# A change to a kernel

A Trainium2 kernel in raw Bass. Each change is traced through the code before it is run; then its result is given, and at the end why.

## The inputs

From the reference program:

~~~python
kernel_name = 'mk_vit_tower_d2_tok_img768_r4_4e2b5f'
~~~

The reference program's inputs, by name, type and shape:

~~~text
x: float32 [64, 3, 84, 84]
L0_tok_conv_w: float32 [192, 3, 16, 16]
L0_tok_conv_b: float32 [192]
L0_tok_pos_table: float32 [1024, 192]
L0_attn_Wk: float32 [192, 768]
L0_attn_Wv: float32 [192, 768]
L0_attn_Wq: float32 [4, 192, 768]
L0_attn_Wt: float32 [4, 64, 64]
L0_attn_bt: float32 [4, 64]
L0_attn_gt: float32 [4, 64]
L0_attn_betat: float32 [4, 64]
L0_attn_Wf: float32 [3072, 768]
L0_attn_bf: float32 [768]
L0_attn_gf: float32 [768]
L0_attn_betaf: float32 [768]
L0_attn_Wo: float32 [768, 192]
L0_attn_bo: float32 [192]
L0_ffn_ln1_g: float32 [192]
L0_ffn_ln1_b: float32 [192]
L0_ffn_qkv_w: float32 [576, 192]
L0_ffn_proj_w: float32 [192, 192]
L0_ffn_proj_b: float32 [192]
L0_ffn_ln2_g: float32 [192]
L0_ffn_ln2_b: float32 [192]
L0_ffn_gate_w: float32 [8, 192]
L0_ffn_gate_b: float32 [8]
L0_ffn_w1: float32 [8, 768, 192]
L0_ffn_b1: float32 [8, 768]
L0_ffn_w2: float32 [8, 192, 768]
L0_ffn_b2: float32 [8, 192]
L1_attn_W_attn: float32 [192, 576]
L1_attn_b_attn: float32 [576]
L1_attn_W_proj: float32 [192, 192]
L1_attn_b_proj: float32 [192]
L1_ffn_Wqkv: float32 [192, 576]
L1_ffn_Wproj: float32 [192, 192]
L1_ffn_Wrouter: float32 [192, 8]
L1_ffn_W1: float32 [8, 192, 768]
L1_ffn_W2: float32 [8, 768, 192]
L1_ffn_ln1_g: float32 [192]
L1_ffn_ln1_b: float32 [192]
L1_ffn_ln2_g: float32 [192]
L1_ffn_ln2_b: float32 [192]
~~~

## The kernel

This version passes the check below. Parts that the changes do not touch are left out, as marked.

~~~python
from contextlib import ExitStack
import concourse.bass as bass
import concourse.mybir as mybir
import numpy as np
from concourse.alu_op_type import AluOpType as ALU
ACT = mybir.ActivationFunctionType
AX = mybir.AxisListType
F32 = mybir.dt.float32
IMAGES, PATCHES, PITCH = 64, 25, 32
PER_TILE = 128 // PITCH
TILES = IMAGES // PER_TILE
GROUPS = 4
GT = TILES // GROUPS
GI = GT * PER_TILE
TOK = GI * PATCHES
PAD = GI * PITCH
D, FC = 192, 96
KC = D // FC
PATCH_K = 3 * 16 * 16
PK = PATCH_K // 128
EPS = 1e-5
LH, LD, LG = 12, 64, 4
INNER = LH * LD
PAIRS = LH // 2
CHUNKS = PAIRS * LG
WM = INNER // 128
QQ = LG * PATCHES
NORM_EPS = 1e-6 * float(np.sqrt(2 * LD))
H, HD = 12, 16
HPC = FC // HD
HQ = 128 // 32
HC = H // HQ
E, FF = 8, 768
FM = FF // 128
RING = 8
assert (E * FM) % RING == 0
def load_shapes():
    shapes = {
        "patches": [TILES, 128, PATCH_K], "conv_w": [128, PK * D], "conv_b": [1, D], "pos": [128, D],
        "wk": [FC, KC * INNER], "wv": [FC, KC * INNER], "wqT": [128, CHUNKS * D], "wt2": [128, LG * 128],
        "bt2": [128, LG], "gt2": [128, LG], "betat2": [128, LG],
        "wf": [WM, 128, CHUNKS * 128], "bf": [128, WM], "gf": [128, WM], "betaf": [128, WM],
        "wo": [128, WM * D], "bo": [1, D],
        "ident": [128, 128], "center": [128, 128], "mean768": [128, 128], "key_sum": [128, 128],
        "var_pick": [128, CHUNKS * 2 * CHUNKS], "rstd_pick": [FC, CHUNKS * 128],
        "slot_mask": [128, 2 * 2], "v_mask": [128, 2 * 128],
        "head_mask": [FC, HPC], "causal": [128, PATCHES], "before": [128, E * E],
    }
    for a in ("a0", "a1", "a2"):
        shapes |= {f"{a}_qkv": [FC, KC * 3 * D], f"{a}_proj": [128, HC * D]}
    shapes |= {"a0_projb": [1, D], "a1_projb": [1, D], "a1_qkb": [FC, 2 * KC], "a1_vb": [1, D]}
    for m in ("m0", "m1"):
        shapes |= {f"{m}_ln1": [FC, 2 * KC], f"{m}_ln2": [FC, 2 * KC], f"{m}_gate": [FC, KC * E],
                   f"{m}_w1": [FC, KC * E * FF], f"{m}_w2": [128, E * FM * D]}
    shapes |= {"m0_gateb": [1, E], "m0_b1": [128, E * FM], "m0_b2": [E, D]}
    return shapes
def build(nc, dram, out, stages=7):
    ctx = ExitStack()
    with ctx:
        def sem(name):
            return ctx.enter_context(nc.semaphore(name))
        def sb(name, shape, scope=ctx):
            return scope.enter_context(nc.sbuf_tensor(name, shape, F32))
        bank = [ctx.enter_context(nc.psum_tensor(f"bank{k}", [128, 512], F32)) for k in range(2)]
        psum_s = ctx.enter_context(nc.psum_tensor("psum_s", [128, H, 128], F32))
        psum_o = ctx.enter_context(nc.psum_tensor("psum_o", [128, H, 128], F32))
        s_flat = psum_s[:, :, :].rearrange("p h f -> p (h f)")
        o_flat = psum_o[:, :, :].rearrange("p h f -> p (h f)")
        PB = [bank[0][:, :], bank[1][:, :]] + [s_flat[:, 512 * k:512 * k + 512] for k in range(3)] \
            + [o_flat[:, 512 * k:512 * k + 512] for k in range(3)]
        hid = sb("hid", [128, TILES, D])
# ... lines 72 to 79 left out
        junk = sb("junk", [128, 1])
        pool_junk = sb("pool_junk", [128, 1])
        xn = sb("xn", [128, GT, D])
        xT = sb("xT", [FC, KC, PAD])
# ... lines 84 to 125 left out
        lin.close()
        late = ExitStack()
        xres = sb("xres", [128, TILES, D], late)
        w1 = sb("w1_sb", [FC, KC, E, FF], late)
        w2 = sb("w2_sb", [128, E, FM, D], late)
        gate_w = sb("gate_w_sb", [FC, 2, KC, E], late)
        gate_b = sb("gate_b_sb", [128, E], late)
        bias1 = sb("b1_sb", [128, E * FM], late)
        bias2 = sb("b2_sb", [E, D], late)
        before = sb("before_sb", [128, E, E], late)
# ... lines 136 to 142 left out
        ln_cols = sb("ln_cols", [FC, 4, 2, KC], late)
# ... lines 144 to 152 left out
        ssum = sb("ssum", [128, 2, H], late)
        srec = sb("srec", [128, 2, H], late)
        aoT = sb("aoT", [128, HC, 128], late)
        he = sb("he", [128, RING, GI, PITCH], late)
        lg = sb("lg", [128, GT, E], late)
        gtr = sb("gtr", [128, GT, E, E], late)
        eqr = sb("eqr", [128, GT, E, E], late)
        rank = sb("rank", [128, GT, E], late)
        picked = sb("picked", [128, GT, E], late)
        lmax = sb("lmax", [128, GT], late)
        lexp = sb("lexp", [128, GT, E], late)
        lsum = sb("lsum", [128, GT], late)
        lrec = sb("lrec", [128, GT], late)
        cw = sb("cw", [128, GT, E], late)
        cwT = sb("cwT", [E, PAD], late)
        late.close()
        ATT = [dict(double=True, causal=False, ln=0), dict(double=False, causal=True, ln=None),
               dict(double=True, causal=False, ln=2)]
        MOE = [dict(ln=1, biased=True), dict(ln=3, biased=False)]
# ... lines 172 to 192 left out
        fused_done, z_ready, z_added, hid_done = map(sem, ("fused_done", "z_ready", "z_added", "hid_done"))
        late_in, late_fill = sem("late_in"), sem("late_fill")
        a2_in = sem("a2_in")
        w_in = [sem(f"w_in{e}") for e in range(E)]
        att_all = {n: sem(f"a_{n}") for n in (
            "xTp", "xTs", "q_p", "q_sb", "k_p", "k_sb", "v_p", "v_sb", "kx", "s_p", "shifted",
            "exp_done", "norm", "p_t", "o_p", "oT_sb", "y_p", "y_done")}
        moe_all = {n: sem(f"m_{n}") for n in (
            "xTp", "xTs", "g_p", "shifted", "exp_done", "cw_ready", "cwT_p", "cwT_sb", "h_p", "h_act", "chain",
            "done")}
        AS = [att_all | {n: sem(f"a{a}_{n}") for n in ("ln", "rs", "chain")} for a in range(3)]
        MS = [moe_all | {n: sem(f"m{m}_{n}") for n in ("ln", "rs", "y_p", "y_acc")} for m in range(2)]
        out_sem = sem("out_sem")
        class Chain:
            def __init__(self, eng, counter, i, per):
                self.eng, self.counter, self.base, self.per, self.n = eng, counter, i * per, per, 0
            def step(self, ins):
                ins.then_inc(self.counter, 1)
                self.n += 1
            def wait(self):
                self.eng.wait_ge(self.counter, self.base + self.n)
            def end(self):
                assert self.n == self.per, (self.n, self.per)
        def row(name, parts, size):
            a = dram[name]
            return bass.AP(a.tensor, 0, [[0, parts], [1, size]])
        def compact(view):
            return view.rearrange("p (b q) -> p b q", q=PITCH)[:, :, 0:PATCHES]
        def front_dve(dve, i, S, src, double):
            rounds = 2 if double else 1
            ch = Chain(dve, S["ln"], i, 4 * rounds)
            for r in range(rounds):
                tiles = src if r == 0 else xres
                if r:
                    ch.wait()
                    dve.memset(junk[:, :], 0.0)
                for t in range(GT):
                    last = dve.bn_stats(stats[:, t, :], tiles[:, bass.ds(i * GT + t, 1), :])
                ch.step(last)
                ch.wait()
                dve.memset(junk[:, :], 0.0)
                for t in range(GT):
                    last = dve.bn_aggr(mv[:, t, :], stats[:, t, :])
                ch.step(last)
                ch.wait()
                ch.step(dve.tensor_scalar(ve[:, :], mv[:, :, 1], EPS, None, ALU.add))
                dve.wait_ge(S["rs"], i * rounds + r + 1)
                for t in range(GT):
                    dst = xres[:, bass.ds(i * GT + t, 1), :] if r + 1 < rounds else xn[:, t, :]
                    last = dve.tensor_scalar(dst, tiles[:, bass.ds(i * GT + t, 1), :], mv[:, t, 0:1],
                                             rstd[:, t:t + 1], ALU.subtract, ALU.mult)
                ch.step(last)
            ch.end()
        def front_pool(pool, i, S, double):
            rounds = 2 if double else 1
            for r in range(rounds):
                pool.wait_ge(S["ln"], i * (4 * rounds) + 4 * r + 3)
                pool.tensor_tensor(rstd[:, :], ve[:, :], half[:, :], ALU.pow).then_inc(S["rs"], 1)
        def front_pe(pe, i, S, double, banks=(0, 1)):
            per = 8 if double else 4
            pe.wait_ge(S["ln"], i * per + per)
            for t in range(GT):
                for k in range(KC):
                    last = pe.transpose(PB[banks[k]][0:FC, 128 * t:128 * t + 128], xn[:, t, FC * k:FC * k + FC],
                                        ident[:, :])
            last.then_inc(S["xTp"], 1)
        def front_act(act, v, S, ln, banks=(0, 1), xT=xT):
            act.wait_ge(S["xTp"], v + 1)
            for k in range(KC):
                if ln is None:
                    last = act.activation(xT[:, k, :], PB[banks[k]][0:FC, :], ACT.Copy)
                else:
                    last = act.activation(xT[:, k, :], PB[banks[k]][0:FC, :], ACT.Identity,
                                          scale=ln_cols[:, ln, 0, k:k + 1], bias=ln_cols[:, ln, 1, k:k + 1])
                last.then_inc(S["xTs"], 1)
        TAIL = dict(mean=1, center=2, square=3, var=6, std=7, rec=8, scale=9, gelu=11, out=19)
        FRONT = 3
        LAG = LG + 1
        LIN_STEPS = CHUNKS + LAG + 2
        def wait_scores(eng, n):
            for b2 in range(2):
                eng.wait_ge(s_ready[b2], n)
        def lin_passes(eng, body):
            body(0, False, True)
            with eng.Fori(1, GROUPS - 1) as i:
                body(i, True, True)
            body(GROUPS - 1, True, False)
        PLACES = {(0, 0): ["front"], (1, 0): ["transpose"], (1, 1): ["q"], (1, 2): ["v"], (1, 3): ["k", "kx0", "kx1"],
                  (2, 0): ["s0"], (2, 1): ["p0"], (2, 2): ["o0"], (2, 3): ["y0"], (2, 4): ["o1", "kx2", "kx3"], (2, 5): ["y1"],
                  (3, 0): ["s1"], (3, 1): ["p1"], (3, 2): ["o2"], (3, 3): ["y2"], (3, 4): ["o3"], (3, 5): ["y3"]}
        JOB_E = E // 2
        GATE_EXP = (0, 3)
        NEXT_FRONT = (7, 2)
        def passes(eng, run):
            run(0, 0, 1, (0, 1, 1), None, (0, 1))
            with eng.Fori(1, GROUPS - 1) as i:
                run(0, i, i * 2, (0, i + 1, i * 2), (1, i - 1, i * 2 + 1), (0, i + 1))
            run(0, GROUPS - 1, 6, (2, 0, 6), (1, 2, 7), (1, 0))
            run(1, 0, 8, (2, 1, 8), (1, 3, 9), (1, 1))
            with eng.Fori(1, GROUPS - 1) as i:
                run(1, i, i + 9, (2, i + 1, i + 9), None, (1, i + 1))
            run(1, GROUPS - 1, 12, None, None, None)
        def first_job(v):
            return isinstance(v, int) and v == 0
        def job_steps(step, eng, job1, job2, e, m):
            job = job1 if e < JOB_E else job2
            if job is not None:
                for name in PLACES.get((e % JOB_E, m), []):
                    step(eng, *job, name)
        def whole_job(step, eng, job):
            for names in PLACES.values():
                for name in names:
                    step(eng, *job, name)
        def stage_done(n):
            return [(emb_free, TILES + 2), (hid_done, TILES), (moe_all["done"], 2 * GROUPS)][n]
        block = ctx.enter_context(nc.Block())
        @block.sync
        def _(sp):
# ... lines 311 to 313 left out
            def load_patches(i, t):
                sp.dma_start(patch_t[:, t, :, :].rearrange("p k n -> p (k n)"),
                             dram["patches"][bass.ds(i * GT + t, 1), :, :].rearrange("o p n -> p (o n)"))\
                  .then_inc(patch_in[t], 16)
# ... lines 318 to 332 left out
            if stages >= 3:
# ... lines 334 to 345 left out
                sp.dma_start(causal[:, :], dram["causal"][:, :]).then_inc(late_in, 16)
                sp.dma_start(before[:, :, :].rearrange("p a b -> p (a b)"), dram["before"][:, :]).then_inc(late_in, 16)
                sp.dma_start(gate_b[:, :], row("m0_gateb", 128, E)).then_inc(late_in, 16)
                sp.dma_start(bias1[:, :], dram["m0_b1"][:, :]).then_inc(late_in, 16)
                sp.dma_start(bias2[:, :], dram["m0_b2"][:, :]).then_inc(late_in, 16)
                def load_expert(n, e):
                    sp.dma_start(w1[:, :, e, :], dram[f"m{n}_w1"].rearrange("p (k e n) -> p k e n", k=KC, e=E)[:, :, e, :])\
                      .then_inc(w_in[e], 16)
                    sp.dma_start(w2[:, e, :, :].rearrange("p m n -> p (m n)"), dram[f"m{n}_w2"][:, FM * D * e:FM * D * e + FM * D])\
                      .then_inc(w_in[e], 16)
                for e in range(E):
                    load_expert(0, e)
                sp.wait_ge(att_all["y_done"], 5 * GT)
                sp.dma_start(qkv_w[0][:, :, :].rearrange("p k n -> p (k n)"), dram["a2_qkv"][:, :]).then_inc(a2_in, 16)
                sp.dma_start(proj_w[0][:, :, :].rearrange("p k n -> p (k n)"), dram["a2_proj"][:, :]).then_inc(a2_in, 16)
                for e in range(E):
                    sp.wait_ge(MS[0]["y_p"], (GROUPS - 1) * (E + 1) + e + 2)
                    load_expert(1, e)
            if stages < 3:
                sp.wait_ge(*stage_done(stages - 1))
                for t in range(TILES):
                    sp.dma_start(out[t, :, :], hid[:, t, :]).then_inc(out_sem, 16)
                sp.wait_ge(out_sem, 16 * TILES)
            else:
# ... lines 370 to 375 left out
        def _(pool):
            if stages >= 2:
                pool.wait_ge(fills, 3)
                pool.memset(kpos[:, :, :, :], 0.0).then_inc(lin_fill, 1)
                pool.memset(kneg[:, :, :, :], 0.0).then_inc(lin_fill, 1)
                def lin_dup(i, tail):
                    pool.wait_ge(lfront["xTs"], i * 2 + 2)
                    if tail:
                        pool.wait_ge(z_ready, i * GT)
                    pool.tensor_tensor(pool_junk[:, :], half[:, 0:1], half[:, 0:1], ALU.mult)
                    for k in range(KC):
                        pool.tensor_copy(xdup[:, k, :, :, :], xT[:, k, :].rearrange("p (b t) -> p b t", t=PITCH).unsqueeze(2)
                                         .to_broadcast([FC, GI, 2, PITCH])).then_inc(xdup_done, 1)
                def lin_pool(i, tail, front):
                    lin_dup(i, tail)
                    if front:
                        front_pool(pool, i + 1, lfront, False)
                front_pool(pool, 0, lfront, False)
                lin_passes(pool, lin_pool)
            def job_pool(pool, n, g, v, name):
                if name == "front":
                    front_pool(pool, g, AS[n], ATT[n]["double"])
            def pass_pool(n, i, jobs, job1, job2, nxt):
                for e in range(E):
                    for m in range(FM):
                        job_steps(job_pool, pool, job1, job2, e, m)
                        if (e, m) == NEXT_FRONT and nxt is not None:
                            front_pool(pool, nxt[1], MS[nxt[0]], False)
            if stages >= 3:
                pool.wait_ge(*stage_done(1))
                pool.memset(pr[:, :, :, :], 0.0).then_inc(late_fill, 1)
                pool.memset(pT[:, :, :], 0.0).then_inc(late_fill, 1)
                pool.memset(vt[:, :, :, :], 0.0).then_inc(late_fill, 1)
                pool.memset(he[:, :, :, PATCHES:PITCH], 0.0).then_inc(late_fill, 1)
                whole_job(job_pool, pool, (0, 0, 0))
                front_pool(pool, 0, MS[0], False)
                passes(pool, pass_pool)
        @block.scalar
        def _(act):
# ... lines 415 to 526 left out
            def job_act(act, n, g, v, name):
                S = att_all
# ... lines 529 to 550 left out
                if name[0] == "o":
                    t = int(name[1])
                    if not (t == 0 and first_job(v)):
                        act.wait_ge(S["y_p"], v * GT + t)
                    act.wait_ge(S["o_p"], v * GT + t + 1)
                    act.activation(aoT[:, :, :].rearrange("p c n -> p (c n)"), PB[6 + t % 2][:, 0:HC * 128], ACT.Copy)\
                       .then_inc(S["oT_sb"], 1)
            def pass_act(n, i, jobs, job1, job2, nxt):
                S, L = MS[n], MOE[n]
                ny = E + L["biased"]
                v = i + GROUPS * n
                for e in range(E):
                    for m in range(FM):
                        k = e * FM + m
                        if (e, m) == (1, 1) and L["biased"]:
                            act.wait_ge(S["cwT_p"], i + 1)
                            act.activation(cwT[:, :], PB[6][0:E, :], ACT.Copy).then_inc(S["cwT_sb"], 1)
                        act.wait_ge(S["h_p"], v * (E * FM) + k + 1)
                        if k >= RING:
                            old = (k - RING) // FM
                            act.wait_ge(S["y_p"], i * ny + old + 1 + L["biased"])
                        act.activation(he[:, k % RING, :, 0:PATCHES],
                                       PB[k % 2][:, 0:TOK].rearrange("p (b q) -> p b q", q=PATCHES), ACT.Gelu,
                                       bias=bias1[:, k:k + 1] if L["biased"] else 0.0).then_inc(S["h_act"], 1)
                        if (e, m) == GATE_EXP:
                            act.wait_ge(S["shifted"], v + 1)
                            act.activation(lexp[:, :, :], lexp[:, :, :], ACT.Exp).then_inc(S["exp_done"], 1)
                        job_steps(job_act, act, job1, job2, e, m)
                if nxt is not None:
                    front_act(act, nxt[1] + GROUPS * nxt[0], MS[nxt[0]], MOE[nxt[0]]["ln"])
            if stages >= 3:
                act.wait_ge(*stage_done(1))
                act.wait_ge(late_in, 16 * LATE_LOADS)
                act.wait_ge(late_fill, 4)
                whole_job(job_act, act, (0, 0, 0))
                front_act(act, 0, MS[0], MOE[0]["ln"])
                passes(act, pass_act)
            if stages < 2:
                act.wait_ge(ident_in, 16)
        @block.vector
        def _(dve):
# ... lines 592 to 664 left out
            def job_dve(dve, n, g, v, name):
                S, L = AS[n], ATT[n]
                base = xres if L["double"] else hid
                if name == "front":
                    if not first_job(v):
                        dve.wait_ge(S["y_done"], v * GT)
                    if n == 1:
                        dve.wait_ge(moe_all["done"], g + 1)
                    dve.memset(junk[:, :], 0.0)
                    front_dve(dve, g, S, hid, L["double"])
                if name == "v":
                    for j in range(2):
                        dve.wait_ge(S["v_p"], v * 2 + j + 1)
# ... lines 678 to 737 left out
                if name[0] == "y":
# ... lines 739 to 742 left out
                    if n < 2:
                        ch.step(last)
                        ch.wait()
                        last = dve.tensor_tensor(tile, tile, proj_b[n][:, :].unsqueeze(1), ALU.add)
                    last.then_inc(S["y_done"], 1)
            def pass_dve(n, i, jobs, job1, job2, nxt):
                S, L = MS[n], MOE[n]
                ny = E + L["biased"]
                v = i + GROUPS * n
                ch = Chain(dve, S["chain"], v, 10)
                dve.wait_ge(S["g_p"], v + 1)
                logits = PB[7][:, 0:GT * E].rearrange("p (t e) -> p t e", e=E)
                if L["biased"]:
# ... lines 756 to 771 left out
                ch.step(dve.tensor_tensor(gtr[:, :, :, :], gtr[:, :, :, :], eqr[:, :, :, :], ALU.add))
                ch.wait()
                ch.step(dve.tensor_reduce(rank[:, :, :], gtr[:, :, :, :], AX.X, ALU.add))
                ch.wait()
                dve.wait_ge(S["exp_done"], v + 1)
                ch.step(dve.scalar_tensor_tensor(picked[:, :, :], rank[:, :, :], 1.5, lexp[:, :, :], ALU.is_lt, ALU.mult))
                ch.wait()
                ch.step(dve.tensor_reduce(lsum[:, :], picked[:, :, :], AX.X, ALU.add))
                ch.wait()
                ch.step(dve.reciprocal(lrec[:, :], lsum[:, :]))
                ch.wait()
                dve.tensor_tensor(cw[:, :, :], picked[:, :, :], lrec[:, :].unsqueeze(2).to_broadcast([128, GT, E]), ALU.mult)\
                   .then_inc(S["cw_ready"], 1)
                dve.wait_ge(S["cw_ready"], v + 1)
                ch.end()
                def add(e):
                    q = e + L["biased"]
                    dve.wait_ge(S["y_p"], i * ny + q + 1)
                    if q >= 1:
                        dve.wait_ge(S["y_acc"], i * ny + q)
                    for t in range(GT):
                        tile = xres[:, bass.ds(i * GT + t, 1), :]
                        part = PB[2 + t // 2][:, D * (t % 2):D * (t % 2) + D].unsqueeze(1)
                        if e < 0:
                            last = dve.tensor_tensor(tile, tile, part, ALU.add)
                        else:
                            last = dve.scalar_tensor_tensor(tile, part, cw[:, t, e:e + 1], tile, ALU.mult, ALU.add)
                    last.then_inc(S["y_acc"], 1)
                for e in range(E):
                    for m in range(FM):
                        job_steps(job_dve, dve, job1, job2, e, m)
                        if (e, m) == NEXT_FRONT and nxt is not None:
                            dve.wait_ge(att_all["y_done"], (job1[2] + 1) * GT)
                            dve.memset(junk[:, :], 0.0)
                            front_dve(dve, nxt[1], MS[nxt[0]], xres, False)
                        if m == 1 and e >= 1:
                            if e == 1 and L["biased"]:
                                add(-1)
                            add(e - 1)
                add(E - 1)
                dve.wait_ge(S["y_acc"], i * ny + ny)
                for t in range(GT):
                    tile = hid[:, bass.ds(i * GT + t, 1), :]
                    last = dve.tensor_tensor(tile, tile, xres[:, bass.ds(i * GT + t, 1), :], ALU.add)
                last.then_inc(S["done"], 1)
            if stages >= 3:
                dve.wait_ge(*stage_done(1))
                dve.wait_ge(late_in, 16 * LATE_LOADS)
                dve.wait_ge(late_fill, 4)
                whole_job(job_dve, dve, (0, 0, 0))
                dve.wait_ge(att_all["y_done"], GT)
                front_dve(dve, 0, MS[0], xres, False)
                passes(dve, pass_dve)
        @block.tensor
        def _(pe):
            pe.wait_ge(conv_in, 48)
# ... lines 828 to 978 left out
            def job_pe(pe, n, g, v, name):
                S = att_all
# ... lines 981 to 1043 left out
            def pass_pe(n, i, jobs, job1, job2, nxt):
                S, L = MS[n], MOE[n]
                ny = E + L["biased"]
                v = i + GROUPS * n
                pe.wait_ge(S["xTs"], v * 2 + 2)
                pe.wait_ge(att_all["oT_sb"], jobs * GT)
                for t in range(GT):
                    for k in range(KC):
                        last = pe.matmul(PB[7][:, E * t:E * t + E], xT[:, k, 128 * t:128 * t + 128], gate_w[:, n, k, :],
                                         start=(k == 0), stop=(k == KC - 1))
                last.then_inc(S["g_p"], 1)
                def second(e):
# ... lines 1056 to 1058 left out
                    else:
                        pe.wait_ge(S["cw_ready"], v + 1)
                    if e >= 0:
                        pe.wait_ge(S["h_act"], v * (E * FM) + e * FM + FM)
                    for t in range(GT):
                        dst = PB[2 + t // 2][:, D * (t % 2):D * (t % 2) + D]
                        if e < 0:
                            last = pe.matmul(dst, cwT[:, 128 * t:128 * t + 128], bias2[:, :], start=True, stop=True)
                            continue
                        for m in range(FM):
                            tok = he[:, (e * FM + m) % RING, PER_TILE * t:PER_TILE * t + PER_TILE, :]
                            last = pe.matmul(dst, tok, w2[:, e, m, :], start=(m == 0), stop=(m == FM - 1))
                    last.then_inc(S["y_p"], 1)
                for e in range(E):
                    pe.wait_ge(w_in[e], 32 * (n + 1))
                    for m in range(FM):
                        k2 = e * FM + m
                        if k2 >= 2:
                            pe.wait_ge(S["h_act"], v * (E * FM) + k2 - 1)
                        for k in range(KC):
                            last = pe.matmul(PB[k2 % 2][:, 0:TOK], w1[:, k, e, 128 * m:128 * m + 128], compact(xT[:, k, :]),
                                             start=(k == 0), stop=(k == KC - 1))
                        last.then_inc(S["h_p"], 1)
                        if (e, m) == (1, 0) and L["biased"]:
                            pe.wait_ge(S["cw_ready"], v + 1)
                            for t in range(GT):
                                last = pe.transpose(PB[6][0:E, 128 * t:128 * t + 128], cw[:, t, :], ident[:, :])
# ... lines 1086 to 1096 left out
            if stages >= 3:
                pe.wait_ge(*stage_done(1))
                pe.wait_ge(late_in, 16 * LATE_LOADS)
                pe.wait_ge(late_fill, 4)
                whole_job(job_pe, pe, (0, 0, 0))
                front_pe(pe, 0, MS[0], False)
                passes(pe, pass_pe)
LIN_LOADS = 17
LATE_LOADS = 20
def layout(x):
    def chunks(w, size):
        return w.reshape(w.shape[0] // size, size, -1).transpose(1, 0, 2).reshape(size, -1)
    def cols(v, size):
        return v.reshape(-1, size).T
    zeros = np.zeros
    f4 = np.float32
# ... lines 1113 to 1157 left out
    after = np.arange(PATCHES)[None] > np.arange(PITCH)[:, None]
    a["causal"] = np.tile(np.where(after, f4(-1e30), f4(0)), (PER_TILE, 1))
    a["before"] = np.tile((np.arange(E)[None] < np.arange(E)[:, None]).astype(f4).reshape(1, -1), (128, 1))
    def spread(w):
        padded = zeros((H, 32, D), f4)
        padded[:, :HD] = w.reshape(H, HD, D)
        return chunks(padded.reshape(H * 32, D), 128)
# ... lines 1165 to 1173 left out
    w1 = {"m0": x["L0_ffn_w1"].transpose(2, 0, 1), "m1": x["L1_ffn_W1"].transpose(1, 0, 2)}
    w2 = {"m0": x["L0_ffn_w2"].transpose(0, 2, 1), "m1": x["L1_ffn_W2"]}
# ... lines 1176 to 1181 left out
def program(nc, stages=7):
    dram = {n: nc.dram_tensor(n, tuple(s), F32, kind="ExternalInput").ap() for n, s in load_shapes().items()}
    out = nc.dram_tensor("out", (TILES, 128, D), F32, kind="ExternalOutput").ap()
    build(nc, dram, out, stages)
# ... lines 1186 to 1196 left out
~~~

## The check

Each version is built for the chip and then run in the instruction-level simulator with its race detector on. The run must end, and the outputs must be finite and agree with the reference within bounds. A version can fail by a data race, a semaphore race, a deadlock, NaN or inf, wrong values, a read of memory that it has not written, or a refusal by the build. The simulator fills memory that was never written with NaN and refuses most reads of bytes that still belong to an earlier tile. The race detector takes semaphore waits and drains, with what follows from them, as order. Queue order serves between TensorE's matmuls and transposes, except in the row-tile case below; on another engine it does not order a compute instruction's write after an earlier compute instruction's read, whatever the distance. It also counts as data races, when nothing orders them, two engines on one PSUM bank and 32-partition quadrant, reads included; two matmuls from different row tiles of one tiling mode into one bank and quadrant; and two Pool instructions in which different Q7 cores both read or both write the same 16 partitions, the cores being counted from each operand's start partition. A wait on an engine's compute instruction covers its earlier compute instructions. Most reads of SBUF or PSUM bytes last written under another tensor's name are refused, padding included.

## Change 1, to the kernel above

~~~diff
--- before.py
+++ after.py
@@ -6,6 +6,7 @@
 ACT = mybir.ActivationFunctionType
 AX = mybir.AxisListType
 F32 = mybir.dt.float32
+F16 = mybir.dt.float16
 IMAGES, PATCHES, PITCH = 64, 25, 32
 PER_TILE = 128 // PITCH
 TILES = IMAGES // PER_TILE
@@ -32,6 +33,8 @@
 HC = H // HQ
 E, FF = 8, 768
 FM = FF // 128
+W_SCALE = 1024.0
+UNITS = 2 * E
 RING = 8
 assert (E * FM) % RING == 0
 def load_shapes():
@@ -59,8 +62,8 @@
     with ctx:
         def sem(name):
             return ctx.enter_context(nc.semaphore(name))
-        def sb(name, shape, scope=ctx):
-            return scope.enter_context(nc.sbuf_tensor(name, shape, F32))
+        def sb(name, shape, scope=ctx, dtype=F32):
+            return scope.enter_context(nc.sbuf_tensor(name, shape, dtype))
         bank = [ctx.enter_context(nc.psum_tensor(f"bank{k}", [128, 512], F32)) for k in range(2)]
         psum_s = ctx.enter_context(nc.psum_tensor("psum_s", [128, H, 128], F32))
         psum_o = ctx.enter_context(nc.psum_tensor("psum_o", [128, H, 128], F32))
@@ -126,8 +129,11 @@
         lin.close()
         late = ExitStack()
         xres = sb("xres", [128, TILES, D], late)
-        w1 = sb("w1_sb", [FC, KC, E, FF], late)
-        w2 = sb("w2_sb", [128, E, FM, D], late)
+        w1 = [sb(f"w1_{half_name}", [FC, KC, E, FF], late, F16) for half_name in ("high", "low")]
+        w2 = [sb(f"w2_{half_name}", [128, E, FM, D], late, F16) for half_name in ("high", "low")]
+        arrival = sb("arrival", [128, KC * FF], late)
+        xh = [sb(f"x_{half_name}", [FC, KC, PAD], late, F16) for half_name in ("high", "low")]
+        gelu_out = sb("gelu_out", [128, 3, TOK], late)
         gate_w = sb("gate_w_sb", [FC, 2, KC, E], late)
         gate_b = sb("gate_b_sb", [128, E], late)
         bias1 = sb("b1_sb", [128, E * FM], late)
@@ -153,7 +159,7 @@
         ssum = sb("ssum", [128, 2, H], late)
         srec = sb("srec", [128, 2, H], late)
         aoT = sb("aoT", [128, HC, 128], late)
-        he = sb("he", [128, RING, GI, PITCH], late)
+        he = [sb(f"he_{half_name}", [128, RING, GI, PITCH], late, F16) for half_name in ("high", "low")]
         lg = sb("lg", [128, GT, E], late)
         gtr = sb("gtr", [128, GT, E, E], late)
         eqr = sb("eqr", [128, GT, E, E], late)
@@ -164,6 +170,7 @@
         lsum = sb("lsum", [128, GT], late)
         lrec = sb("lrec", [128, GT], late)
         cw = sb("cw", [128, GT, E], late)
+        cw_y = sb("cw_y", [128, GT, E], late)
         cwT = sb("cwT", [E, PAD], late)
         late.close()
         ATT = [dict(double=True, causal=False, ln=0), dict(double=False, causal=True, ln=None),
@@ -193,13 +200,13 @@
         fused_done, z_ready, z_added, hid_done = map(sem, ("fused_done", "z_ready", "z_added", "hid_done"))
         late_in, late_fill = sem("late_in"), sem("late_fill")
         a2_in = sem("a2_in")
-        w_in = [sem(f"w_in{e}") for e in range(E)]
+        unit_in, unit_high, unit_low = sem("unit_in"), sem("unit_high"), sem("unit_low")
         att_all = {n: sem(f"a_{n}") for n in (
             "xTp", "xTs", "q_p", "q_sb", "k_p", "k_sb", "v_p", "v_sb", "kx", "s_p", "shifted",
             "exp_done", "norm", "p_t", "o_p", "oT_sb", "y_p", "y_done")}
         moe_all = {n: sem(f"m_{n}") for n in (
-            "xTp", "xTs", "g_p", "shifted", "exp_done", "cw_ready", "cwT_p", "cwT_sb", "h_p", "h_act", "chain",
-            "done")}
+            "xTp", "xTs", "g_p", "shifted", "exp_done", "cw_ready", "cwT_p", "cwT_sb", "h_p", "h_act", "h_low", "chain",
+            "done", "x_high", "x_low")}
         AS = [att_all | {n: sem(f"a{a}_{n}") for n in ("ln", "rs", "chain")} for a in range(3)]
         MS = [moe_all | {n: sem(f"m{m}_{n}") for n in ("ln", "rs", "y_p", "y_acc")} for m in range(2)]
         out_sem = sem("out_sem")
@@ -283,6 +290,7 @@
         JOB_E = E // 2
         GATE_EXP = (0, 3)
         NEXT_FRONT = (7, 2)
+        HALVES = ((0, 0), (0, 1), (1, 0))
         def passes(eng, run):
             run(0, 0, 1, (0, 1, 1), None, (0, 1))
             with eng.Fori(1, GROUPS - 1) as i:
@@ -292,6 +300,25 @@
             with eng.Fori(1, GROUPS - 1) as i:
                 run(1, i, i + 9, (2, i + 1, i + 9), None, (1, i + 1))
             run(1, GROUPS - 1, 12, None, None, None)
+        def unit(u):
+            e = u // 2
+            if u % 2 == 0:
+                return arrival[0:FC, 0:KC * FF].rearrange("p (k n) -> p k n", k=KC), [w[:, :, e, :] for w in w1]
+            return arrival[:, 0:FM * D].rearrange("p (m n) -> p m n", n=D), [w[:, e, :, :] for w in w2]
+        def units_after(n, i, e, m):
+            first_pass = isinstance(i, int) and (n, i) == (0, 0)
+            last_pass = isinstance(i, int) and (n, i) == (0, GROUPS - 1)
+            next_pass = isinstance(i, int) and (n, i) == (1, 0)
+            at = {2: 0, 4: 1}.get(m)
+            if at is None:
+                return []
+            if first_pass and e < JOB_E:
+                return [(0, UNITS // 2 + 2 * e + at)]
+            if last_pass and e >= 1:
+                return [(1, 2 * (e - 1) + at)]
+            if next_pass and e == 0:
+                return [(1, UNITS - 2 + at)]
+            return []
         def first_job(v):
             return isinstance(v, int) and v == 0
         def job_steps(step, eng, job1, job2, e, m):
@@ -299,10 +326,15 @@
             if job is not None:
                 for name in PLACES.get((e % JOB_E, m), []):
                     step(eng, *job, name)
-        def whole_job(step, eng, job):
+        def whole_job(step, eng, job, split=None):
+            u = 0
             for names in PLACES.values():
                 for name in names:
                     step(eng, *job, name)
+                if split is not None and u < UNITS // 2:
+                    split(0, u)
+                    u += 1
+            assert split is None or u == UNITS // 2
         def stage_done(n):
             return [(emb_free, TILES + 2), (hid_done, TILES), (moe_all["done"], 2 * GROUPS)][n]
         block = ctx.enter_context(nc.Block())
@@ -348,19 +380,22 @@
                 sp.dma_start(gate_b[:, :], row("m0_gateb", 128, E)).then_inc(late_in, 16)
                 sp.dma_start(bias1[:, :], dram["m0_b1"][:, :]).then_inc(late_in, 16)
                 sp.dma_start(bias2[:, :], dram["m0_b2"][:, :]).then_inc(late_in, 16)
-                def load_expert(n, e):
-                    sp.dma_start(w1[:, :, e, :], dram[f"m{n}_w1"].rearrange("p (k e n) -> p k e n", k=KC, e=E)[:, :, e, :])\
-                      .then_inc(w_in[e], 16)
-                    sp.dma_start(w2[:, e, :, :].rearrange("p m n -> p (m n)"), dram[f"m{n}_w2"][:, FM * D * e:FM * D * e + FM * D])\
-                      .then_inc(w_in[e], 16)
-                for e in range(E):
-                    load_expert(0, e)
+                def load_unit(n, u):
+                    e = u // 2
+                    if n or u:
+                        sp.wait_ge(unit_low, n * UNITS + u)
+                    if u % 2 == 0:
+                        part = dram[f"m{n}_w1"].rearrange("p (k e n) -> p k e n", k=KC, e=E)[:, :, e, :]
+                    else:
+                        part = dram[f"m{n}_w2"][:, FM * D * e:FM * D * e + FM * D].rearrange("p (m n) -> p m n", n=D)
+                    sp.dma_start(unit(u)[0], part).then_inc(unit_in, 16)
+                for u in range(UNITS):
+                    load_unit(0, u)
                 sp.wait_ge(att_all["y_done"], 5 * GT)
                 sp.dma_start(qkv_w[0][:, :, :].rearrange("p k n -> p (k n)"), dram["a2_qkv"][:, :]).then_inc(a2_in, 16)
                 sp.dma_start(proj_w[0][:, :, :].rearrange("p k n -> p (k n)"), dram["a2_proj"][:, :]).then_inc(a2_in, 16)
-                for e in range(E):
-                    sp.wait_ge(MS[0]["y_p"], (GROUPS - 1) * (E + 1) + e + 2)
-                    load_expert(1, e)
+                for u in range(UNITS):
+                    load_unit(1, u)
             if stages < 3:
                 sp.wait_ge(*stage_done(stages - 1))
                 for t in range(TILES):
@@ -406,7 +441,8 @@
                 pool.memset(pr[:, :, :, :], 0.0).then_inc(late_fill, 1)
                 pool.memset(pT[:, :, :], 0.0).then_inc(late_fill, 1)
                 pool.memset(vt[:, :, :, :], 0.0).then_inc(late_fill, 1)
-                pool.memset(he[:, :, :, PATCHES:PITCH], 0.0).then_inc(late_fill, 1)
+                for part in he:
+                    pool.memset(part[:, :, :, PATCHES:PITCH], 0.0).then_inc(late_fill, 1)
                 whole_job(job_pool, pool, (0, 0, 0))
                 front_pool(pool, 0, MS[0], False)
                 passes(pool, pass_pool)
@@ -555,6 +591,18 @@
                     act.wait_ge(S["o_p"], v * GT + t + 1)
                     act.activation(aoT[:, :, :].rearrange("p c n -> p (c n)"), PB[6 + t % 2][:, 0:HC * 128], ACT.Copy)\
                        .then_inc(S["oT_sb"], 1)
+            def split_act(n, u):
+                source, (high, low) = unit(u)
+                act.wait_ge(unit_in, 16 * (n * UNITS + u + 1))
+                if n == 1:
+                    act.wait_ge(MS[0]["y_p"], (GROUPS - 1) * (E + 1) + u // 2 + 2)
+                act.activation(high, source, ACT.Copy, scale=W_SCALE).then_inc(unit_high, 1)
+            def x_high_act(v, n):
+                act.wait_ge(moe_all["xTp"], v + 1)
+                for k in range(KC):
+                    ln = MOE[n]["ln"]
+                    act.activation(xh[0][:, k, :], PB[k][0:FC, :], ACT.Identity, scale=ln_cols[:, ln, 0, k:k + 1],
+                                   bias=ln_cols[:, ln, 1, k:k + 1]).then_inc(moe_all["x_high"], 1)
             def pass_act(n, i, jobs, job1, job2, nxt):
                 S, L = MS[n], MOE[n]
                 ny = E + L["biased"]
@@ -569,21 +617,30 @@
                         if k >= RING:
                             old = (k - RING) // FM
                             act.wait_ge(S["y_p"], i * ny + old + 1 + L["biased"])
-                        act.activation(he[:, k % RING, :, 0:PATCHES],
+                        if k >= 3:
+                            act.wait_ge(S["h_low"], v * (E * FM) + k - 2)
+                        bias = bias1[:, k:k + 1] if L["biased"] else 0.0
+                        act.activation(he[0][:, k % RING, :, 0:PATCHES],
                                        PB[k % 2][:, 0:TOK].rearrange("p (b q) -> p b q", q=PATCHES), ACT.Gelu,
-                                       bias=bias1[:, k:k + 1] if L["biased"] else 0.0).then_inc(S["h_act"], 1)
+                                       bias=bias, scale=1 / W_SCALE)
+                        act.activation(gelu_out[:, k % 3, :], PB[k % 2][:, 0:TOK], ACT.Gelu,
+                                       bias=bias, scale=1 / W_SCALE).then_inc(S["h_act"], 1)
                         if (e, m) == GATE_EXP:
                             act.wait_ge(S["shifted"], v + 1)
                             act.activation(lexp[:, :, :], lexp[:, :, :], ACT.Exp).then_inc(S["exp_done"], 1)
+                        for what in units_after(n, i, e, m):
+                            split_act(*what)
                         job_steps(job_act, act, job1, job2, e, m)
                 if nxt is not None:
                     front_act(act, nxt[1] + GROUPS * nxt[0], MS[nxt[0]], MOE[nxt[0]]["ln"])
+                    x_high_act(nxt[1] + GROUPS * nxt[0], nxt[0])
             if stages >= 3:
                 act.wait_ge(*stage_done(1))
                 act.wait_ge(late_in, 16 * LATE_LOADS)
-                act.wait_ge(late_fill, 4)
-                whole_job(job_act, act, (0, 0, 0))
+                act.wait_ge(late_fill, 5)
+                whole_job(job_act, act, (0, 0, 0), split_act)
                 front_act(act, 0, MS[0], MOE[0]["ln"])
+                x_high_act(0, 0)
                 passes(act, pass_act)
             if stages < 2:
                 act.wait_ge(ident_in, 16)
@@ -745,11 +802,19 @@
                         ch.wait()
                         last = dve.tensor_tensor(tile, tile, proj_b[n][:, :].unsqueeze(1), ALU.add)
                     last.then_inc(S["y_done"], 1)
+            def split_dve(n, u):
+                source, (high, low) = unit(u)
+                dve.wait_ge(unit_high, n * UNITS + u + 1)
+                dve.scalar_tensor_tensor(low, source, W_SCALE, high, ALU.mult, ALU.subtract).then_inc(unit_low, 1)
+            def x_low_dve(v):
+                dve.wait_ge(moe_all["xTs"], v * KC + KC)
+                dve.wait_ge(moe_all["x_high"], v * KC + KC)
+                dve.tensor_tensor(xh[1][:, :, :], xT[:, :, :], xh[0][:, :, :], ALU.subtract).then_inc(moe_all["x_low"], 1)
             def pass_dve(n, i, jobs, job1, job2, nxt):
                 S, L = MS[n], MOE[n]
                 ny = E + L["biased"]
                 v = i + GROUPS * n
-                ch = Chain(dve, S["chain"], v, 10)
+                ch = Chain(dve, S["chain"], v, 11)
                 dve.wait_ge(S["g_p"], v + 1)
                 logits = PB[7][:, 0:GT * E].rearrange("p (t e) -> p t e", e=E)
                 if L["biased"]:
@@ -783,6 +848,8 @@
                 dve.tensor_tensor(cw[:, :, :], picked[:, :, :], lrec[:, :].unsqueeze(2).to_broadcast([128, GT, E]), ALU.mult)\
                    .then_inc(S["cw_ready"], 1)
                 dve.wait_ge(S["cw_ready"], v + 1)
+                ch.step(dve.tensor_scalar(cw_y[:, :, :], cw[:, :, :], 1 / W_SCALE, None, ALU.mult))
+                ch.wait()
                 ch.end()
                 def add(e):
                     q = e + L["biased"]
@@ -795,10 +862,17 @@
                         if e < 0:
                             last = dve.tensor_tensor(tile, tile, part, ALU.add)
                         else:
-                            last = dve.scalar_tensor_tensor(tile, part, cw[:, t, e:e + 1], tile, ALU.mult, ALU.add)
+                            last = dve.scalar_tensor_tensor(tile, part, cw_y[:, t, e:e + 1], tile, ALU.mult, ALU.add)
                     last.then_inc(S["y_acc"], 1)
                 for e in range(E):
                     for m in range(FM):
+                        k = e * FM + m
+                        dve.wait_ge(S["h_act"], v * (E * FM) + k + 1)
+                        dve.tensor_tensor(he[1][:, k % RING, :, 0:PATCHES],
+                                          gelu_out[:, k % 3, :].rearrange("p (b q) -> p b q", q=PATCHES),
+                                          he[0][:, k % RING, :, 0:PATCHES], ALU.subtract).then_inc(S["h_low"], 1)
+                        for what in units_after(n, i, e, m):
+                            split_dve(*what)
                         job_steps(job_dve, dve, job1, job2, e, m)
                         if (e, m) == NEXT_FRONT and nxt is not None:
                             dve.wait_ge(att_all["y_done"], (job1[2] + 1) * GT)
@@ -808,6 +882,8 @@
                             if e == 1 and L["biased"]:
                                 add(-1)
                             add(e - 1)
+                if nxt is not None:
+                    x_low_dve(nxt[1] + GROUPS * nxt[0])
                 add(E - 1)
                 dve.wait_ge(S["y_acc"], i * ny + ny)
                 for t in range(GT):
@@ -817,10 +893,11 @@
             if stages >= 3:
                 dve.wait_ge(*stage_done(1))
                 dve.wait_ge(late_in, 16 * LATE_LOADS)
-                dve.wait_ge(late_fill, 4)
-                whole_job(job_dve, dve, (0, 0, 0))
+                dve.wait_ge(late_fill, 5)
+                whole_job(job_dve, dve, (0, 0, 0), split_dve)
                 dve.wait_ge(att_all["y_done"], GT)
                 front_dve(dve, 0, MS[0], xres, False)
+                x_low_dve(0)
                 passes(dve, pass_dve)
         @block.tensor
         def _(pe):
@@ -1046,6 +1123,7 @@
                 ny = E + L["biased"]
                 v = i + GROUPS * n
                 pe.wait_ge(S["xTs"], v * 2 + 2)
+                pe.wait_ge(S["x_low"], v + 1)
                 pe.wait_ge(att_all["oT_sb"], jobs * GT)
                 for t in range(GT):
                     for k in range(KC):
@@ -1059,25 +1137,28 @@
                     else:
                         pe.wait_ge(S["cw_ready"], v + 1)
                     if e >= 0:
-                        pe.wait_ge(S["h_act"], v * (E * FM) + e * FM + FM)
+                        pe.wait_ge(S["h_low"], v * (E * FM) + e * FM + FM)
                     for t in range(GT):
                         dst = PB[2 + t // 2][:, D * (t % 2):D * (t % 2) + D]
                         if e < 0:
                             last = pe.matmul(dst, cwT[:, 128 * t:128 * t + 128], bias2[:, :], start=True, stop=True)
                             continue
                         for m in range(FM):
-                            tok = he[:, (e * FM + m) % RING, PER_TILE * t:PER_TILE * t + PER_TILE, :]
-                            last = pe.matmul(dst, tok, w2[:, e, m, :], start=(m == 0), stop=(m == FM - 1))
+                            for r, (a, b) in enumerate(HALVES):
+                                tok = he[b][:, (e * FM + m) % RING, PER_TILE * t:PER_TILE * t + PER_TILE, :]
+                                last = pe.matmul(dst, tok, w2[a][:, e, m, :], start=(m == 0 and r == 0),
+                                                 stop=(m == FM - 1 and r == 2))
                     last.then_inc(S["y_p"], 1)
                 for e in range(E):
-                    pe.wait_ge(w_in[e], 32 * (n + 1))
+                    pe.wait_ge(unit_low, n * UNITS + 2 * e + 2)
                     for m in range(FM):
                         k2 = e * FM + m
                         if k2 >= 2:
                             pe.wait_ge(S["h_act"], v * (E * FM) + k2 - 1)
                         for k in range(KC):
-                            last = pe.matmul(PB[k2 % 2][:, 0:TOK], w1[:, k, e, 128 * m:128 * m + 128], compact(xT[:, k, :]),
-                                             start=(k == 0), stop=(k == KC - 1))
+                            for r, (a, b) in enumerate(HALVES):
+                                last = pe.matmul(PB[k2 % 2][:, 0:TOK], w1[a][:, k, e, 128 * m:128 * m + 128], compact(xh[b][:, k, :]),
+                                                 start=(k == 0 and r == 0), stop=(k == KC - 1 and r == 2))
                         last.then_inc(S["h_p"], 1)
                         if (e, m) == (1, 0) and L["biased"]:
                             pe.wait_ge(S["cw_ready"], v + 1)
@@ -1097,7 +1178,7 @@
             if stages >= 3:
                 pe.wait_ge(*stage_done(1))
                 pe.wait_ge(late_in, 16 * LATE_LOADS)
-                pe.wait_ge(late_fill, 4)
+                pe.wait_ge(late_fill, 5)
                 whole_job(job_pe, pe, (0, 0, 0))
                 front_pe(pe, 0, MS[0], False)
                 passes(pe, pass_pe)
~~~

### Trace

**Step 1. The hunks in order.**
- Constants: `F16`, `W_SCALE = 1024.0`, `UNITS` = 16; `sb` takes a dtype.
- `w1`, `w2`, `he` become pairs of fp16 tensors. New: `arrival`, `xh` (a pair), `gelu_out` (3 slots), `cw_y`.
- Semaphores: `w_in` goes. `unit_in`, `unit_high`, `unit_low`, `h_low`, `x_high`, `x_low` come.
- `HALVES`, `unit`, `units_after`; `whole_job` takes a `split`.
- SP: `load_unit` replaces `load_expert`, each load waiting on `unit_low`.
- Pool: two memsets for `he`; `late_fill` waits go from 4 to 5.
- ACT: `split_act`, `x_high_act`, two Gelu activations per k, a wait on `h_low` from k = 3.
- DVE: `split_dve`, `x_low_dve`, a chain of 11, `cw_y`, and a subtract per k that increments `h_low`.
- PE: waits on `x_low`, `h_low`, `unit_low`; three fp16 products per former matmul.

**Step 2. Space and operands.** `w1` was 2·8·768·4 = 49152 bytes per partition and is now two of 24576. `w2` stays at 36864 and `he` at 16384. Growth is `arrival` 6144, `xh` 2·2·512·2 = 4096, `gelu_out` 3·400·4 = 4800 and `cw_y` 128, or 15168 bytes. The total cannot be formed, because several allocations are left out. The fp16 outputs all lie in SBUF, so the PSUM rule on 4-byte writes does not touch them. PSUM operands number at most one per DVE instruction here.

**Step 3. Does the single `arrival` buffer stay ordered?** Load u waits `unit_low >= n*16 + u`, except the very first. `split_act` waits `unit_in >= 16*(n*16+u+1)`. With u = 0, 16; then `unit_high` = 1, `split_dve` reads both source and high, and `unit_low` = 1 admits load 1. One DMA is in flight at a time, so the DMA count is unambiguous. ACT's read finished before `unit_high`, which DVE waited on. Ordered.

**Step 4. The unit counts.** `PLACES` has 16 entries, so `whole_job` splits u = 0..7 and its assert holds. In pass (0, 0), e = 0..3 at m = 2 and 4 gives 8 + 2e + at: 8..15. In pass (0, 3), e = 1..7 gives 0..13, and pass (1, 0) gives 14 and 15 at e = 0. PE at (0, e = 4) wants `unit_low >= 10`, already split in e = 0. For e = 7 of pass (1, 0) it wants 32, split at e = 0. Those counts meet. The first-pass test `isinstance(i, int)` keeps loop registers out.

**Step 5. `late_fill` and `x_low`.** The increments are `pr`, `pT`, `vt`, two for `he`: 5, matching the waits. `x_low_dve(0)` waits `xTs >= 2` and `x_high >= 2`, both from ACT after the transposes; PE then waits `x_low >= 1` before its pass. The writers of `xh` precede its readers.

**Step 6. The `he` low half.** DVE writes `he[1][k % 8]` after `h_act >= v*48 + k + 1`. The second activation carries that increment, and a wait on it covers the first, which wrote `he[0]`. For slot reuse ACT waits `y_p` for the old expert before its write, so DVE inherits that order.

**Step 7. Can the new ACT wait be met? First pass, v = 0.** ACT's loop, k = 0, 1, 2: no `h_low` wait; three activations leave `h_act` = 3. At k = 3, `(e, m)` = (0, 3): `act.wait_ge(S["h_low"], v * (E * FM) + k - 2)` needs `h_low >= 1`. Only after that wait come the two activations and then `if (e, m) == GATE_EXP`, with `GATE_EXP = (0, 3)`, whose `act.activation(lexp..., ACT.Exp)` increments `exp_done`. So ACT's `exp_done` increment stands behind `h_low >= 1`.

**Step 8. Who raises `h_low`?** The one increment is in `pass_dve`, in `for e in range(E): for m in range(FM):`, on the `he[1]` subtract. That loop follows the router chain, in which DVE executes `dve.wait_ge(S["exp_done"], v + 1)`, here `exp_done >= 1`, then `picked`, `lsum`, `lrec`, `cw`, `cw_y`. DVE therefore cannot issue the k = 0 subtract before `exp_done` = 1.

**Step 9. Is there another source for either count?** `exp_done` in `S` is `moe_all["exp_done"]`; the attention jobs use `att_all`, a separate semaphore, because `MS` is `moe_all` plus its own names. The diff adds no other `h_low` increment and leaves `GATE_EXP` alone. The left-out part of `pass_dve` (before the `gtr` add) belongs to the passing code, where `h_low` did not exist. ACT is a strict FIFO by the Trainium skill's TensorE page, and its wait precedes the exponential in its stream. The cycle is closed: ACT at k = 3 waits for DVE's k = 0 subtract; DVE waits for ACT's exponential.

**Step 10. Is it reached?** Before the cycle ACT needs `h_p >= 1..4`. PE waits `unit_low >= 2` for e = 0, already 8 after `whole_job`, and for k2 = 2 `h_act >= 1`, for k2 = 3 `h_act >= 2`; all are met. At (0, 2) ACT runs `split_act(0, 8)`: it waits `unit_in >= 144`, which SP's load 8 supplies once `unit_low` = 8, so this passes and leaves `unit_high` = 9. DVE's `split_dve(0, 8)` lies beyond its stall. ACT thus arrives at k = 3 and stops there; PE halts later on `h_act`.

**Step 11. The other places.** `cw_y` is rewritten in the next pass after DVE's final wait on `y_acc`, so its reads are finished. The scaling is consistent: `w1` carries 1024, undone by `scale=1 / W_SCALE`; `w2` carries 1024, undone by `cw_y`, while the bias part with `e < 0` stays unscaled.

**Step 12. Weighing.** The cycle of step 9 lies in the first mixture pass and holds on every schedule, since both waits precede the increments that would meet them. Space remains an uncertainty from unseen lines, with 15168 bytes of growth. The forecast is that the run stops with ACT on `h_low` and DVE on `exp_done`.

Verdict before the run: it deadlocks (chance of passing: 3 in 100).

### Result

The version deadlocked.

~~~text
DeadlockException: Deadlock detected!
simulate(): machine quiescent with 29 timeline(s) still parked — deadlock:
  core 0 I-12425: parked on SemWait { wait: SyncWait { sync_type: semaphore, id: 191, ant_name: Some("m_h_act"), wait_mode: sem_ge_imm, wait_value: Some(4), wait_reg: None }, receive_overhead_ns: 29 }
  core 0 I-177: parked on SemWait { wait: SyncWait { sync_type: semaphore, id: 163, ant_name: Some("unit_low"), wait_mode: sem_ge_imm, wait_value: Some(9), wait_reg: None }, receive_overhead_ns: 0 }
  core 0 I-2643: parked on SemWait { wait: SyncWait { sync_type: semaphore, id: 192, ant_name: Some("m_h_low"), wait_mode: sem_ge_imm, wait_value: Some(1), wait_reg: None }, receive_overhead_ns: 8 }
[cut]
~~~

## Trying a fix

Step 9 found this cycle. `m_h_low` at 1 is ACT at k = 3; `m_h_act` at 4 is PE at k2 = 5; `unit_low` at 9 is SP's load 9. DVE's `exp_done` entry falls in the cut part. The exponential must precede ACT's first `h_low` wait.

~~~diff
--- before.py
+++ after.py
@@ -289,5 +289,5 @@
                   (3, 0): ["s1"], (3, 1): ["p1"], (3, 2): ["o2"], (3, 3): ["y2"], (3, 4): ["o3"], (3, 5): ["y3"]}
         JOB_E = E // 2
-        GATE_EXP = (0, 3)
+        GATE_EXP = (0, 2)
         NEXT_FRONT = (7, 2)
         HALVES = ((0, 0), (0, 1), (1, 0))
~~~

At k = 2 ACT has no `h_low` wait, so the exponential needs only `shifted`, raised by DVE before its `exp_done` wait. DVE then enters the subtract loop, and `split_act(0, 8)` follows the exponential. Later passes order their `gelu_out` reuse through `x_low`. The build already fitted the space. The main risk is a second fault in the pass handovers or the expert splits, hidden until now, or in left-out PE lines; the printed counts meet. Chance of passing: 85 in 100.

The patched version passed the check.

The run confirms that moving the exponential to `(0, 2)` cures the deadlock; the patched version was not run on a chip. "The exponential must precede ACT's first `h_low` wait" is too strong: DVE could instead do its first subtract before waiting on `exp_done`. That `shifted` is raised before that wait rests on left-out lines. Given up: ACT's Gelu for k = 3 now queues behind the wait on `shifted`.

## Why change 1 failed

The deciding rule is in the code: a wait holds the later instructions of its own queue, so two queues whose waits each stand before the increment that the other needs both stop. The Trainium skill calls ACT and DVE strict FIFO, so a chip would hang too (not run). The starting kernel had no `h_low`; ACT reached the exponential without waiting for a subtract.

The trace in hindsight. The cause was found: steps 7 to 9 decided it, and the passing run bears them out.

Two counts are wrong but harmless. Step 4's "`PLACES` has 16 entries" is false: it has 17, and the assert still holds because the split stops at 8. Step 7's "three activations leave `h_act` = 3" should be six activations, three of which increment. Step 1's "each load waiting on `unit_low`" is also too wide: the very first load does not wait, as step 3 says.

Step 10 is confirmed by the parked waits of PE and SP. The message comes from `simulate()`, so the failing version had been built, which settles step 12's space doubt. Step 9 rested partly on the omitted start of `pass_dve`; the message and the patched version's pass agree with it. No second fault showed once the cycle was gone.

To carry over. When a new cross-engine wait goes into a loop on one engine, find what that engine issues after the wait, and check that the engine raising the semaphore does not need it, directly or through a third engine, earlier in its own stream.
